# Pre-layernorm ReLU graph attention with residual, 16 batches, eight heads

A Trainium2 kernel in raw Bass, and a series of changes to it. Each change is traced through the code, then its result is given.

The kernel runs 16 batches through a software pipeline: a first slot, a `Fori` loop of two slots per trip and a last slot, so that batch b's attention overlaps the layer norm and projections of batch b+1. The vector engine makes layer-norm statistics, masks scores and takes their row extreme; GpSimd normalises, adds the residual bias and splits q and k into high and low parts, which DMAs on the sync queue stack along the contraction dimension. The tensor engine does projections, scores, transposes and mixing into PSUM, while the scalar engine evacuates PSUM and computes exponentials with row sums. Scores, masked scores and probabilities live in rings of four tiles, and several other buffers are doubled by batch parity. All ordering between engines is by explicit semaphores, most of whose wait counts are computed from the batch and tile index.

## The reference

~~~python
import numpy as np
import jax
import jax.numpy as jnp
def _softmax(x, axis=-1):
    return jax.nn.softmax(x, axis=axis)
def _gelu(x):
    return jax.nn.gelu(x, approximate=True)
def _silu(x):
    return jax.nn.silu(x)
def _sigmoid(x):
    return jax.nn.sigmoid(x)
def _layernorm(x, axis=-1, eps=1e-05):
    m = jnp.mean(x, axis=axis, keepdims=True)
    v = jnp.var(x, axis=axis, keepdims=True)
    return (x - m) / jnp.sqrt(v + eps)
def _scatter_add(tgt, idx, src, axis=0):
    return tgt.at[idx].add(src)
def _segment_sum(src, seg, n):
    return jax.ops.segment_sum(src, seg, n)
kernel_name = 'mk_adj_preln_d1_adj_r2_1a02b4'
def setup_inputs(seed: int=0):
    np.random.seed(seed)
    _w = jnp.asarray
    def _rec_inputs():
        import jax
        import jax.numpy as jnp
        _gk = jax.random.key(seed)
        x = -0.0002928 + 1 * jax.random.normal(jax.random.fold_in(_gk, 1), (16, 512, 256), jnp.float32)
        _a = jax.random.bernoulli(jax.random.fold_in(_gk, 2), 0.03125, (512, 512))
        _a = jnp.logical_or(_a, jnp.swapaxes(_a, -1, -2))
        _a = jnp.logical_or(_a, jnp.eye(512, dtype=bool))
        _af = _a.astype(jnp.float32)
        adj = _af
        return (x, adj)
    x, adj = _rec_inputs()
    def _L0_gnn_setup():
        import jax, jax.numpy as jnp
        import numpy as np
        B, N, D, H = (4, 1024, 256, 8)
        HD = D // H
        key = jax.random.key(seed)
        ks = jax.random.split(key, 10)
        x = jax.random.normal(ks[0], (B, N, D), dtype=jnp.float32)
        adj = (jax.random.uniform(ks[1], (N, N)) < 0.1).astype(jnp.float32)
        s = 1.0 / np.sqrt(D)
        Wq = jax.random.normal(ks[2], (D, D), dtype=jnp.float32) * s
        Wk = jax.random.normal(ks[3], (D, D), dtype=jnp.float32) * s
        Wv = jax.random.normal(ks[4], (D, D), dtype=jnp.float32) * s
        Wo = jax.random.normal(ks[5], (D, D), dtype=jnp.float32) * s
        bq = jnp.zeros((D,), jnp.float32)
        bk = jnp.zeros((D,), jnp.float32)
        bv = jnp.zeros((D,), jnp.float32)
        bo = jnp.zeros((D,), jnp.float32)
        return {'x': x, 'adj': adj, 'Wq': Wq, 'bq': bq, 'Wk': Wk, 'bk': bk, 'Wv': Wv, 'bv': bv, 'Wo': Wo, 'bo': bo}
    _L0_gnn_all = _L0_gnn_setup()
    _L0_gnn_in = {k: v for k, v in _L0_gnn_all.items() if k in ('Wq', 'bq', 'Wk', 'bk', 'Wv', 'bv', 'Wo', 'bo')}
    del _L0_gnn_all
    return {'x': x, 'adj': adj, 'L0_gnn_Wq': _L0_gnn_in['Wq'], 'L0_gnn_bq': _L0_gnn_in['bq'], 'L0_gnn_Wk': _L0_gnn_in['Wk'], 'L0_gnn_bk': _L0_gnn_in['bk'], 'L0_gnn_Wv': _L0_gnn_in['Wv'], 'L0_gnn_bv': _L0_gnn_in['bv'], 'L0_gnn_Wo': _L0_gnn_in['Wo'], 'L0_gnn_bo': _L0_gnn_in['bo']}
def reference(x, adj, L0_gnn_Wq, L0_gnn_bq, L0_gnn_Wk, L0_gnn_bk, L0_gnn_Wv, L0_gnn_bv, L0_gnn_Wo, L0_gnn_bo):
    import jax
    import jax.numpy as jnp
    def _L0_gnn_ref(x, adj, Wq, bq, Wk, bk, Wv, bv, Wo, bo):
        import jax, jax.numpy as jnp
        import numpy as np
        B, N, D, H = (4, 1024, 256, 8)
        HD = D // H
        b, n, d = x.shape
        q = (x @ Wq + bq).reshape(b, n, H, HD)
        k = (x @ Wk + bk).reshape(b, n, H, HD)
        v = (x @ Wv + bv).reshape(b, n, H, HD)
        scores = jnp.einsum('bqhd,bkhd->bhqk', q, k) / jnp.sqrt(jnp.float32(HD))
        scores = scores + (1.0 - adj)[None, None, :, :] * -1000000000.0
        attn = jax.nn.softmax(scores, axis=-1)
        out = jnp.einsum('bhqk,bkhd->bqhd', attn, v).reshape(b, n, d)
        return out @ Wo + bo
    h = jnp.maximum(_layernorm(x, axis=-1), 0.0)
    x = x + _L0_gnn_ref(h, adj, L0_gnn_Wq, L0_gnn_bq, L0_gnn_Wk, L0_gnn_bk, L0_gnn_Wv, L0_gnn_bv, L0_gnn_Wo, L0_gnn_bo)
    return x
_drawn_inputs = setup_inputs
def setup_inputs(seed=0):
    import zlib
    import numpy as np
    out = dict(_drawn_inputs(seed))
    spreads = {'L0_gnn_bq': (0.0, 0.8),
     'L0_gnn_bk': (0.0, 0.8),
     'L0_gnn_bv': (0.0, 0.1),
     'L0_gnn_bo': (0.0, 0.1)}
    factors = {}
    for name, (base, spread) in spreads.items():
        noise = np.random.default_rng([zlib.crc32(name.encode()), seed]).standard_normal(out[name].shape)
        drawn = base * np.exp(spread * noise) if base else spread * noise
        out[name] = jnp.asarray(drawn.astype(out[name].dtype))
    for name, factor in factors.items():
        out[name] = (out[name] * factor).astype(out[name].dtype)
    return out
~~~

## The kernel

This version passes the check below.

~~~python
from contextlib import ExitStack
import concourse.bass as bass
from concourse import mybir
ALU = mybir.AluOpType
ACT = mybir.ActivationFunctionType
F32 = mybir.dt.float32
F32R = mybir.dt.float32r
P = 128
HEADS = 8
GROUP = 4
EPS = 1e-5
BIG = 1e9
HUGE = 3.0e38
SCORES_AHEAD = 4
MASK_AHEAD = 3
EXP_AHEAD = 2
RING = 4
MIX_AT = 1
STATS_AT = (3, 4)
VARIANCE_AT = 5
RECIP_SUM_AT = (14, 30)
RECIP_AT = (18, 2)
ATTN_AT = (19, 3)
OUT_AT = (5, 7)
TURN_H_AT = (9, 11)
Q_AT = (12, 20)
K_AT = (14, 22)
V_AT = (24, 26)
def graph_attention(nc, x, adj, wq, bq, wk, bk, wv, bv, wo, bo, out):
    NB, N, D = x.shape
    HD = D // HEADS
    R = N // P
    C = D // P
    TILES = HEADS * R
    GRAINS = TILES // GROUP
    GT = GROUP * R
    SCALE = float(HD) ** -0.5
    assert HD == 32 and R == 4 and C == 2 and GROUP * HD == P and NB % 2 == 0
    x_rows = x.rearrange("b (p r) d -> b p r d", r=R)
    out_rows = out.rearrange("b (p r) d -> b p r d", r=R)
    with ExitStack() as ctx:
        def sb(name, shape, dt=F32):
            return ctx.enter_context(nc.sbuf_tensor(name, shape, dt))
        def psum(name, shape):
            return ctx.enter_context(nc.psum_tensor(name, shape, F32))
        def sem(name):
            return ctx.enter_context(nc.semaphore(name))
        ident = sb("ident", [P, P])
        minus_half = sb("minus_half", [P, R])
        mask = sb("mask", [P, R, N])
        w_q, w_k, w_v, w_o = (sb(n, [P, C, D]) for n in ("w_q", "w_k", "w_v", "w_o"))
        bias_q = sb("bias_q", [P, C])
        bias_qs = sb("bias_qs", [P, C])
        bias_k = sb("bias_k", [P, C])
        bias_v = sb("bias_v", [P, D])
        bias_o = sb("bias_o", [P, D])
        adj_in = sb("adj_in", [P, R, N])
        x_in = sb("x_in", [P, R, D])
        residual = sb("residual", [P, 2, R, D])
        bn = sb("bn", [P, R, 6])
        meanvar = sb("meanvar", [P, R, 2])
        variance = sb("variance", [P, R])
        rstd = sb("rstd", [P, R])
        h = sb("h", [P, R, D])
        hT = sb("hT", [P, C, N])
        full = sb("full", [P, 2, N])
        split = sb("split", [P, C, 4, N], F32R)
        stack = sb("stack", [P, 2, HEADS, 2, N], F32R)
        v = sb("v", [P, 2, R, D])
        masked = sb("masked", [P, RING, N])
        negmax = sb("negmax", [P, TILES])
        probs = sb("probs", [P, RING, N])
        sums = sb("sums", [P, 2, TILES])
        probsT = sb("probsT", [P, 2, GROUP, R, P])
        recip = sb("recip", [P, 2, GT])
        recip_wide = sb("recip_wide", [P, R, GROUP, HD])
        recipT = sb("recipT", [P, N])
        attnT = sb("attnT", [P, 2, N])
        y = sb("y", [P, R, D])
        ps_scores = psum("ps_scores", [P, RING, N])
        ps_turned = psum("ps_turned", [P, 2, R, P])
        ps_mixed = psum("ps_mixed", [P, R, P])
        ps_misc = psum("ps_misc", [P, N])
        const_loaded, bias_loaded = sem("const_loaded"), sem("bias_loaded")
        ident_made, bias_scaled, mask_made = sem("ident_made"), sem("bias_scaled"), sem("mask_made")
        x_loaded = sem("x_loaded")
        bn_made, meanvar_made = sem("bn_made"), sem("meanvar_made")
        variance_made, rstd_made = sem("variance_made"), sem("rstd_made")
        h_made, residual_made = sem("h_made"), sem("residual_made")
        hT_ready, hT_out_act, hT_out_dve = sem("hT_ready"), sem("hT_out_act"), sem("hT_out_dve")
        qk_ready, full_made, hi_made, split_made = sem("qk_ready"), sem("full_made"), sem("hi_made"), sem("split_made")
        stacked = [sem(f"stacked{g}") for g in range(2)]
        v_ready, v_made = sem("v_ready"), sem("v_made")
        scores_ready, masked_made, probs_made = sem("scores_ready"), sem("masked_made"), sem("probs_made")
        turned, turned_out_act, turned_out_dve = sem("turned"), sem("turned_out_act"), sem("turned_out_dve")
        mixed = sem("mixed")
        recip_made, recip_spread = sem("recip_made"), sem("recip_spread")
        recipT_ready, recipT_made = sem("recipT_ready"), sem("recipT_made")
        attnT_made, out_ready, y_made = sem("attnT_made"), sem("out_ready"), sem("y_made")
        y_stored = [sem(f"y_stored{i}") for i in range(2)]
        block = ctx.enter_context(nc.Block())
        def slots(eng, slot):
            slot(0, 0, True, False)
            with eng.Fori(0, NB // 2 - 1) as i:
                slot(i * 2 + 1, 1, False, False)
                slot(i * 2 + 2, 0, False, False)
            slot(NB - 1, 1, False, True)
        @block.sync
        def _(sp):
            def load_x(b):
                sp.dma_start(x_in[:], x_rows[b]).then_inc(x_loaded, 16)
            def stack_half(b, par, c):
                sp.wait_ge(split_made, b * 4 + 2 * c + 2)
                for j in range(GROUP):
                    for s, q_part, k_part in ((0, 0, 2), (1, 0, 3), (2, 1, 2), (3, 1, 3)):
                        src = split[HD * j:HD * j + HD, c, q_part:k_part + 1:k_part - q_part, :]
                        sp.dma_start(stack[HD * s:HD * s + HD, par, GROUP * c + j].bitcast(F32),
                                     src.bitcast(F32)).then_inc(stacked[c], 16)
            def store(b, half):
                sp.wait_ge(y_made, b * 2 + half + 1)
                sp.wait_ge(const_loaded, 64)
                sp.dma_start(out_rows[b][:, 2 * half:2 * half + 2, :],
                             y[:, 2 * half:2 * half + 2, :]).then_inc(y_stored[half], 16)
            def slot(b, par, first, last):
                if not last:
                    sp.wait_ge(residual_made, b + 1)
                    sp.wait_ge(const_loaded, 64)
                    load_x(b + 1)
                if not first:
                    store(b - 1, 0)
                    store(b - 1, 1)
                if not last:
                    if not first:
                        sp.wait_ge(scores_ready, b * TILES)
                        sp.wait_ge(const_loaded, 64)
                    stack_half(b + 1, 1 - par, 0)
                    stack_half(b + 1, 1 - par, 1)
            load_x(0)
            for dst, src in ((w_q, wq), (w_k, wk), (w_v, wv), (w_o, wo)):
                sp.dma_start(dst[:], src.rearrange("(c p) n -> p c n", p=P)).then_inc(const_loaded, 16)
            stack_half(0, 0, 0)
            stack_half(0, 0, 1)
            slots(sp, slot)
            store(NB - 1, 0)
            store(NB - 1, 1)
            sp.wait_ge(y_stored[0], 16 * NB)
            sp.wait_ge(y_stored[1], 16 * NB)
        @block.gpsimd
        def _(pool):
            def normalise(b):
                pool.wait_ge(meanvar_made, b * R + R)
                pool.wait_ge(bias_loaded, 80)
                pool.tensor_scalar(variance[:], meanvar[:, :, 1], EPS, None, ALU.add).then_inc(variance_made, 1)
                pool.wait_ge(variance_made, b + 1)
                pool.tensor_tensor(rstd[:], variance[:], minus_half[:], ALU.pow).then_inc(rstd_made, 1)
                pool.wait_ge(rstd_made, b + 1)
                if not isinstance(b, int) or b > 0:
                    pool.wait_ge(hT_ready, b * C)
                pool.wait_ge(bias_loaded, 80)
                for r in range(R):
                    pool.tensor_scalar(h[:, r], x_in[:, r], meanvar[:, r, 0:1], rstd[:, r:r + 1],
                                       ALU.subtract, ALU.mult).then_inc(h_made, 1)
            def add_residual(b, par, fresh):
                if not fresh:
                    pool.wait_ge(y_made, b * 2 - 2)
                pool.tensor_tensor(residual[:, par], x_in[:], bias_o[:].unsqueeze(1).to_broadcast([P, R, D]),
                                   ALU.add).then_inc(residual_made, 1)
            def split_parts(b, c, i):
                n = b * 4 + 2 * c + i + 1
                pool.wait_ge(full_made, n)
                if not isinstance(b, int) or b > 0:
                    pool.wait_ge(stacked[c], b * (256))
                hi, lo = split[:, c, 2 * i], split[:, c, 2 * i + 1]
                pool.wait_ge(bias_loaded, 80)
                pool.tensor_copy(hi, full[:, i]).then_inc(hi_made, 1)
                pool.wait_ge(hi_made, n)
                pool.tensor_tensor(lo, full[:, i], hi.bitcast(F32), ALU.subtract).then_inc(split_made, 1)
            def spread_recip(b, g, fresh):
                pool.wait_ge(recip_made, b * 2 + g + 1)
                if not fresh:
                    pool.wait_ge(recipT_ready, b * 2 + g)
                pool.wait_ge(bias_loaded, 80)
                pool.tensor_copy(recip_wide[:], recip[:, g].rearrange("p (r j) -> p r j", j=GROUP)
                                 .unsqueeze(3).to_broadcast([P, R, GROUP, HD])).then_inc(recip_spread, 1)
            def slot(b, par, first, last):
                if not first:
                    spread_recip(b - 1, 1, False)
                if not last:
                    normalise(b + 1)
                    add_residual(b + 1, 1 - par, first)
                    split_parts(b + 1, 0, 0)
                    split_parts(b + 1, 0, 1)
                spread_recip(b, 0, first)
                if not last:
                    split_parts(b + 1, 1, 0)
                    split_parts(b + 1, 1, 1)
            pool.memset(ident[:], 0.0).then_inc(ident_made, 1)
            pool.memset(minus_half[:], -0.5).then_inc(ident_made, 1)
            pool.wait_ge(ident_made, 2)
            pool.affine_select(out=ident[:], in_=ident[:], compare_op=ALU.not_equal, fill=1.0, base=0,
                               pattern=[[-1, P]], channel_multiplier=1).then_inc(ident_made, 1)
            pool.wait_ge(bias_loaded, 80)
            pool.tensor_scalar(bias_qs[:], bias_q[:], SCALE, None, ALU.mult).then_inc(bias_scaled, 1)
            normalise(0)
            for r in range(R):
                pool.tensor_scalar(mask[:, r].rearrange("p (k q) -> p k q", k=R),
                                   adj_in[:, r].rearrange("p (q k) -> p k q", k=R),
                                   1.0, BIG, ALU.subtract, ALU.mult).then_inc(mask_made, 1)
            add_residual(0, 0, True)
            for c in range(C):
                split_parts(0, c, 0)
                split_parts(0, c, 1)
            slots(pool, slot)
            spread_recip(NB - 1, 1, False)
        @block.scalar
        def _(act):
            def exponentials(b, par, u):
                t = b * TILES + u
                w = u % TILES
                act.wait_ge(masked_made, t + 1)
                if not isinstance(b, int) or t >= RING:
                    act.wait_ge(turned, t + 1 - RING)
                act.activation(probs[:, w % RING], masked[:, w % RING], ACT.Exp, scale=-1.0,
                               bias=negmax[:, w:w + 1],
                               accum_out=sums[:, par, w:w + 1]).then_inc(probs_made, 1)
            def take_turned(b, u, first):
                grain, j = u // GROUP, u % GROUP
                act.wait_ge(turned, b * TILES + u + 1)
                if not first or grain >= 2:
                    act.wait_ge(mixed, b * GRAINS + grain - 1)
                act.copy(probsT[:, grain % 2, j], ps_turned[:, u % 2]).then_inc(turned_out_act, 1)
            def take_hT(b):
                act.wait_ge(hT_ready, b * C + 1)
                act.activation(hT[:, 0], ps_misc[:], ACT.Relu).then_inc(hT_out_act, 1)
            def take_qk(b, c, i, fresh):
                act.wait_ge(qk_ready, b * 4 + 2 * c + i + 1)
                if not fresh:
                    act.wait_ge(split_made, b * 4 + 2 * c + i - 1)
                if i == 0:
                    act.activation(full[:, 0], ps_misc[:], ACT.Identity, scale=SCALE,
                                   bias=bias_qs[:, c:c + 1]).then_inc(full_made, 1)
                else:
                    act.activation(full[:, 1], ps_misc[:], ACT.Identity,
                                   bias=bias_k[:, c:c + 1]).then_inc(full_made, 1)
            def take_recipT(b, g, fresh):
                act.wait_ge(recipT_ready, b * 2 + g + 1)
                if not fresh:
                    act.wait_ge(attnT_made, b * 2 + g)
                act.copy(recipT[:], ps_misc[:]).then_inc(recipT_made, 1)
            def slot(b, par, first, last):
                for u in range(TILES):
                    ahead = u + EXP_AHEAD
                    if not last or ahead < TILES:
                        exponentials(b, par ^ (ahead >= TILES), ahead)
                    if u % 2 == 0:
                        take_turned(b, u, first)
                    if u == RECIP_AT[1] and not first:
                        take_recipT(b - 1, 1, False)
                    if u == RECIP_AT[0]:
                        take_recipT(b, 0, first)
                    if not last:
                        if u == TURN_H_AT[0]:
                            take_hT(b + 1)
                        for c in range(C):
                            if u == Q_AT[c] + 1:
                                take_qk(b + 1, c, 0, False)
                            if u == K_AT[c] + 1:
                                take_qk(b + 1, c, 1, False)
            act.dma_start(bias_q[:], bq.rearrange("(c p) -> p c", p=P), allow_slow_non_contiguous=True).then_inc(bias_loaded, 16)
            act.dma_start(bias_k[:], bk.rearrange("(c p) -> p c", p=P), allow_slow_non_contiguous=True).then_inc(bias_loaded, 16)
            act.dma_start(bias_v[:], bv.unsqueeze(0).to_broadcast([P, D])).then_inc(bias_loaded, 16)
            act.dma_start(bias_o[:], bo.unsqueeze(0).to_broadcast([P, D])).then_inc(bias_loaded, 16)
            act.dma_start(adj_in[:], adj.rearrange("(p r) k -> p r k", r=R)).then_inc(bias_loaded, 16)
            take_hT(0)
            act.wait_ge(bias_scaled, 1)
            act.wait_ge(bias_loaded, 80)
            for c in range(C):
                take_qk(0, c, 0, c == 0)
                take_qk(0, c, 1, c == 0)
            for u in range(EXP_AHEAD):
                exponentials(0, 0, u)
            slots(act, slot)
            take_recipT(NB - 1, 1, False)
        @block.vector
        def _(dve):
            def statistics(b, rows):
                if rows[0] == 0:
                    dve.wait_ge(x_loaded, b * 16 + 16)
                for r in rows:
                    dve.bn_stats(bn[:, r], x_in[:, r]).then_inc(bn_made, 1)
            def mean_and_variance(b):
                dve.wait_ge(bn_made, b * R + R)
                if not isinstance(b, int) or b > 0:
                    dve.wait_ge(h_made, b * R)
                dve.wait_ge(bias_loaded, 80)
                for r in range(R):
                    dve.bn_aggr(meanvar[:, r], bn[:, r]).then_inc(meanvar_made, 1)
            def mask_tile(b, u):
                t = b * TILES + u
                w = u % TILES
                r = w // GROUP % R
                dve.wait_ge(scores_ready, t + 1)
                if not isinstance(b, int) or t >= RING:
                    dve.wait_ge(probs_made, t + 1 - RING)
                dve.wait_ge(mask_made, R)
                dve.tensor_tensor_reduce(out=masked[:, w % RING], in0=ps_scores[:, w % RING],
                                         in1=mask[:, r], scale=-1.0, scalar=HUGE, op0=ALU.add,
                                         op1=ALU.min, accum_out=negmax[:, w:w + 1]).then_inc(masked_made, 1)
            def take_turned(b, u, first):
                grain, j = u // GROUP, u % GROUP
                dve.wait_ge(turned, b * TILES + u + 1)
                if not first or grain >= 2:
                    dve.wait_ge(mixed, b * GRAINS + grain - 1)
                dve.tensor_copy(probsT[:, grain % 2, j], ps_turned[:, u % 2]).then_inc(turned_out_dve, 1)
            def take_hT(b):
                dve.wait_ge(hT_ready, b * C + 2)
                dve.tensor_scalar(hT[:, 1], ps_misc[:], 0.0, None, ALU.max).then_inc(hT_out_dve, 1)
            def take_v(b, par, half):
                dve.wait_ge(v_ready, b * 2 + half + 1)
                dve.tensor_tensor(v[:, par, 2 * half:2 * half + 2], ps_misc[:].rearrange("p (r d) -> p r d", r=2),
                                  bias_v[:].unsqueeze(1).to_broadcast([P, 2, D]), ALU.add).then_inc(v_made, 1)
            def invert_sums(b, par, g, first):
                dve.wait_ge(probs_made, b * TILES + GT * (g + 1))
                if not first:
                    dve.wait_ge(recip_spread, b * 2 + g - 1)
                dve.reciprocal(recip[:, g], sums[:, par, GT * g:GT * g + GT]).then_inc(recip_made, 1)
            def divide(b, g):
                dve.wait_ge(mixed, b * GRAINS + R * (g + 1))
                dve.wait_ge(recipT_made, b * 2 + g + 1)
                dve.tensor_tensor(attnT[:, g], ps_mixed[:].rearrange("p r q -> p (r q)"), recipT[:],
                                  ALU.mult).then_inc(attnT_made, 1)
            def take_y(b, par, half, fresh):
                dve.wait_ge(out_ready, b * 2 + half + 1)
                dve.wait_ge(residual_made, b + 1)
                if not fresh:
                    dve.wait_ge(y_stored[half], b * 16)
                dve.tensor_tensor(y[:, 2 * half:2 * half + 2], ps_misc[:].rearrange("p (r d) -> p r d", r=2),
                                  residual[:, par, 2 * half:2 * half + 2], ALU.add).then_inc(y_made, 1)
            def slot(b, par, first, last):
                for u in range(TILES):
                    ahead = u + MASK_AHEAD
                    if not last or ahead < TILES:
                        mask_tile(b, ahead)
                    if u % 2 == 1:
                        take_turned(b, u, first)
                    for g in range(2):
                        if u == RECIP_SUM_AT[g]:
                            invert_sums(b, par, g, first)
                    if u == ATTN_AT[1] and not first:
                        divide(b - 1, 1)
                    if u == ATTN_AT[0]:
                        divide(b, 0)
                    for half in range(2):
                        if u == OUT_AT[half] and not first:
                            take_y(b - 1, 1 - par, half, isinstance(b, int) and b == 1)
                    if not last:
                        for half in range(2):
                            if u == STATS_AT[half]:
                                statistics(b + 1, (2 * half, 2 * half + 1))
                            if u == V_AT[half]:
                                take_v(b + 1, 1 - par, half)
                        if u == VARIANCE_AT:
                            mean_and_variance(b + 1)
                        if u == TURN_H_AT[1]:
                            take_hT(b + 1)
            statistics(0, range(R))
            mean_and_variance(0)
            take_hT(0)
            dve.wait_ge(bias_loaded, 80)
            take_v(0, 0, 0)
            take_v(0, 0, 1)
            for u in range(MASK_AHEAD):
                mask_tile(0, u)
            slots(dve, slot)
            divide(NB - 1, 1)
            take_y(NB - 1, 1, 0, False)
            take_y(NB - 1, 1, 1, False)
        @block.tensor
        def _(pe):
            def scores(b, par, u):
                t = b * TILES + u
                w = u % TILES
                g, r, j = w // GT, w // GROUP % R, w % GROUP
                if r == 0 and j == 0:
                    pe.wait_ge(stacked[g], (b + u // TILES) * 256 + 256)
                if not isinstance(b, int) or t >= RING:
                    pe.wait_ge(masked_made, t + 1 - RING)
                pe.matmul(ps_scores[:, w % RING], stack[:, par, GROUP * g + j, 0, r * P:r * P + P],
                          stack[:, par, GROUP * g + j, 1], start=True, stop=True).then_inc(scores_ready, 1)
            def turn(b, u, first):
                t = b * TILES + u
                pe.wait_ge(probs_made, t + 1)
                if not first or u >= 2:
                    before = b * (TILES // 2) + u // 2
                    pe.wait_ge(turned_out_act if u % 2 == 0 else turned_out_dve, before)
                for k in range(R):
                    last = pe.transpose(ps_turned[:, u % 2, k], probs[:, u % RING, k * P:k * P + P], ident[:])
                last.then_inc(turned, 1)
            def mix(b, par, grain, first):
                g, r = grain // R, grain % R
                pe.wait_ge(turned_out_act, b * (TILES // 2) + 2 * grain + 2)
                pe.wait_ge(turned_out_dve, b * (TILES // 2) + 2 * grain + 2)
                pe.wait_ge(v_made, b * 2 + 2)
                if r == 0 and not (first and g == 0):
                    pe.wait_ge(attnT_made, b * 2 + g)
                for k in range(R):
                    for j in range(GROUP):
                        head = GROUP * g + j
                        last = pe.matmul(ps_mixed[HD * j:HD * j + HD, r], v[:, par, k, head * HD:head * HD + HD],
                                         probsT[:, grain % 2, j, k], start=(k == 0), stop=(k == R - 1))
                last.then_inc(mixed, 1)
            def turn_recip(b, g):
                pe.wait_ge(recip_spread, b * 2 + g + 1)
                for r in range(R):
                    last = pe.transpose(ps_misc[:, r * P:r * P + P],
                                        recip_wide[:, r].rearrange("p j d -> p (j d)"), ident[:])
                last.then_inc(recipT_ready, 1)
            def project_out(b, half):
                pe.wait_ge(attnT_made, b * 2 + 2)
                for i in range(2):
                    r = 2 * half + i
                    for g in range(2):
                        last = pe.matmul(ps_misc[:, i * D:i * D + D], attnT[:, g, r * P:r * P + P], w_o[:, g],
                                         start=(g == 0), stop=(g == 1))
                last.then_inc(out_ready, 1)
            def turn_h(b, c):
                pe.wait_ge(h_made, b * R + R)
                for r in range(R):
                    last = pe.transpose(ps_misc[:, r * P:r * P + P], h[:, r, c * P:c * P + P], ident[:])
                last.then_inc(hT_ready, 1)
            def project_qk(b, w, half, c):
                m = pe.matmul(ps_misc[:], w[:, c, half * P:half * P + P], hT[:, c],
                              start=(c == 0), stop=(c == C - 1))
                if c == C - 1:
                    m.then_inc(qk_ready, 1)
            def project_v(b, half):
                for i in range(2):
                    r = 2 * half + i
                    for c in range(C):
                        last = pe.matmul(ps_misc[:, i * D:i * D + D], hT[:, c, r * P:r * P + P], w_v[:, c],
                                         start=(c == 0), stop=(c == C - 1))
                last.then_inc(v_ready, 1)
            def piece_of_last(b, u):
                if u == RECIP_AT[1]:
                    turn_recip(b, 1)
                if u == OUT_AT[0]:
                    pe.wait_ge(recipT_made, b * 2 + 2)
                    project_out(b, 0)
                if u == OUT_AT[1]:
                    pe.wait_ge(y_made, b * 2 + 1)
                    project_out(b, 1)
            def piece_of_next(b, u, first):
                if u == TURN_H_AT[0]:
                    if not first:
                        pe.wait_ge(y_made, b * 2 - 2)
                    turn_h(b, 0)
                if u == TURN_H_AT[1]:
                    pe.wait_ge(hT_out_act, b + 1)
                    turn_h(b, 1)
                if u == Q_AT[0]:
                    pe.wait_ge(hT_out_act, b + 1)
                    pe.wait_ge(hT_out_dve, b + 1)
                if u == K_AT[0]:
                    pe.wait_ge(full_made, b * 4 + 1)
                if u == K_AT[1]:
                    pe.wait_ge(full_made, b * 4 + 3)
                for half in range(2):
                    for c in range(C):
                        if u == Q_AT[half] + c:
                            project_qk(b, w_q, half, c)
                        if u == K_AT[half] + c:
                            project_qk(b, w_k, half, c)
                if u == V_AT[0]:
                    pe.wait_ge(full_made, b * 4 + 4)
                    project_v(b, 0)
                if u == V_AT[1]:
                    pe.wait_ge(v_made, b * 2 + 1)
                    project_v(b, 1)
            def slot(b, par, first, last):
                for u in range(TILES):
                    ahead = u + SCORES_AHEAD
                    if not last or ahead < TILES:
                        scores(b, par ^ (ahead >= TILES), ahead)
                    turn(b, u, first)
                    if u % GROUP == MIX_AT:
                        if u >= GROUP:
                            mix(b, par, u // GROUP - 1, first)
                        elif not first:
                            mix(b - 1, 1 - par, GRAINS - 1, False)
                    if not first:
                        if u == RECIP_AT[1]:
                            pe.wait_ge(v_made, b * 2 + 2)
                        piece_of_last(b - 1, u)
                    if u == RECIP_AT[0]:
                        if last:
                            pe.wait_ge(y_made, b * 2)
                        else:
                            pe.wait_ge(full_made, b * 4 + 4 + 2)
                        turn_recip(b, 0)
                    if not last:
                        if u == Q_AT[1]:
                            pe.wait_ge(recipT_made, b * 2 + 1)
                        if u == TURN_H_AT[0] and first:
                            pe.wait_ge(v_made, 2)
                        piece_of_next(b + 1, u, first)
            pe.wait_ge(ident_made, 3)
            pe.wait_ge(const_loaded, 64)
            for u in range(TILES):
                if u == Q_AT[1]:
                    pe.wait_ge(full_made, 2)
                piece_of_next(0, u, True)
            for u in range(SCORES_AHEAD):
                scores(0, 0, u)
            slots(pe, slot)
            mix(NB - 1, 1, GRAINS - 1, False)
            pe.wait_ge(recipT_made, NB * 2 - 1)
            for u in (RECIP_AT[1], *OUT_AT):
                piece_of_last(NB - 1, u)
_INS = ["x", "adj", "L0_gnn_Wq", "L0_gnn_bq", "L0_gnn_Wk", "L0_gnn_bk", "L0_gnn_Wv", "L0_gnn_bv",
        "L0_gnn_Wo", "L0_gnn_bo"]
def kernel(**inputs):
    import concourse.bacc as bacc
    import numpy as np
    from concourse.bass_utils import run_bass_kernel_spmd
    nc = bacc.Bacc("TRN2", target_bir_lowering=False, num_devices=1)
    arrays, args = {}, []
    for name in _INS:
        a = np.ascontiguousarray(inputs[name])
        arrays[f"in_{name}_dram"] = a
        args.append(nc.dram_tensor(f"in_{name}_dram", a.shape, mybir.dt.from_np(a.dtype), kind="ExternalInput").ap())
    shape = inputs["x"].shape
    args.append(nc.dram_tensor("out_0_dram", shape, F32, kind="ExternalOutput").ap())
    graph_attention(nc, *args)
    r = run_bass_kernel_spmd(nc, [arrays], core_ids=[0])
    return r.results[0]["out_0_dram"]
~~~

## The check

Each version is built for the chip and then run in the instruction-level simulator with its race detector on. The run must end, and the outputs must be finite and agree with the reference within bounds. A version can fail by a data race (a PSUM bank conflict among them), a semaphore race, a deadlock, NaN or inf, wrong values, a read of memory that it has not written, or a refusal by the build. The simulator fills memory that was never written with NaN and refuses most reads of bytes that still belong to an earlier tile.

## Change 1, to the kernel above

~~~diff
--- before.py
+++ after.py
@@ -149,14 +149,14 @@
         def _(pool):
             def normalise(b):
                 pool.wait_ge(meanvar_made, b * R + R)
-                pool.wait_ge(bias_loaded, 80)
+                pool.nop(nofuse=True)
                 pool.tensor_scalar(variance[:], meanvar[:, :, 1], EPS, None, ALU.add).then_inc(variance_made, 1)
                 pool.wait_ge(variance_made, b + 1)
                 pool.tensor_tensor(rstd[:], variance[:], minus_half[:], ALU.pow).then_inc(rstd_made, 1)
                 pool.wait_ge(rstd_made, b + 1)
                 if not isinstance(b, int) or b > 0:
                     pool.wait_ge(hT_ready, b * C)
-                pool.wait_ge(bias_loaded, 80)
+                pool.nop(nofuse=True)
                 for r in range(R):
                     pool.tensor_scalar(h[:, r], x_in[:, r], meanvar[:, r, 0:1], rstd[:, r:r + 1],
                                        ALU.subtract, ALU.mult).then_inc(h_made, 1)
@@ -171,7 +171,7 @@
                 if not isinstance(b, int) or b > 0:
                     pool.wait_ge(stacked[c], b * (256))
                 hi, lo = split[:, c, 2 * i], split[:, c, 2 * i + 1]
-                pool.wait_ge(bias_loaded, 80)
+                pool.nop(nofuse=True)
                 pool.tensor_copy(hi, full[:, i]).then_inc(hi_made, 1)
                 pool.wait_ge(hi_made, n)
                 pool.tensor_tensor(lo, full[:, i], hi.bitcast(F32), ALU.subtract).then_inc(split_made, 1)
@@ -179,7 +179,6 @@
                 pool.wait_ge(recip_made, b * 2 + g + 1)
                 if not fresh:
                     pool.wait_ge(recipT_ready, b * 2 + g)
-                pool.wait_ge(bias_loaded, 80)
                 pool.tensor_copy(recip_wide[:], recip[:, g].rearrange("p (r j) -> p r j", j=GROUP)
                                  .unsqueeze(3).to_broadcast([P, R, GROUP, HD])).then_inc(recip_spread, 1)
             def slot(b, par, first, last):
@@ -195,8 +194,7 @@
                     split_parts(b + 1, 1, 0)
                     split_parts(b + 1, 1, 1)
             pool.memset(ident[:], 0.0).then_inc(ident_made, 1)
-            pool.memset(minus_half[:], -0.5).then_inc(ident_made, 1)
-            pool.wait_ge(ident_made, 2)
+            pool.wait_ge(ident_made, 1)
             pool.affine_select(out=ident[:], in_=ident[:], compare_op=ALU.not_equal, fill=1.0, base=0,
                                pattern=[[-1, P]], channel_multiplier=1).then_inc(ident_made, 1)
             pool.wait_ge(bias_loaded, 80)
@@ -266,8 +264,8 @@
                                 take_qk(b + 1, c, 0, False)
                             if u == K_AT[c] + 1:
                                 take_qk(b + 1, c, 1, False)
-            act.dma_start(bias_q[:], bq.rearrange("(c p) -> p c", p=P), allow_slow_non_contiguous=True).then_inc(bias_loaded, 16)
-            act.dma_start(bias_k[:], bk.rearrange("(c p) -> p c", p=P), allow_slow_non_contiguous=True).then_inc(bias_loaded, 16)
+            act.dma_start(bias_q[:], bq.rearrange("(c p) -> p c", p=P)).then_inc(bias_loaded, 16)
+            act.dma_start(bias_k[:], bk.rearrange("(c p) -> p c", p=P)).then_inc(bias_loaded, 16)
             act.dma_start(bias_v[:], bv.unsqueeze(0).to_broadcast([P, D])).then_inc(bias_loaded, 16)
             act.dma_start(bias_o[:], bo.unsqueeze(0).to_broadcast([P, D])).then_inc(bias_loaded, 16)
             act.dma_start(adj_in[:], adj.rearrange("(p r) k -> p r k", r=R)).then_inc(bias_loaded, 16)
@@ -292,7 +290,7 @@
                 dve.wait_ge(bn_made, b * R + R)
                 if not isinstance(b, int) or b > 0:
                     dve.wait_ge(h_made, b * R)
-                dve.wait_ge(bias_loaded, 80)
+                dve.nop(nofuse=True)
                 for r in range(R):
                     dve.bn_aggr(meanvar[:, r], bn[:, r]).then_inc(meanvar_made, 1)
             def mask_tile(b, u):
@@ -302,7 +300,7 @@
                 dve.wait_ge(scores_ready, t + 1)
                 if not isinstance(b, int) or t >= RING:
                     dve.wait_ge(probs_made, t + 1 - RING)
-                dve.wait_ge(mask_made, R)
+                dve.nop(nofuse=True)
                 dve.tensor_tensor_reduce(out=masked[:, w % RING], in0=ps_scores[:, w % RING],
                                          in1=mask[:, r], scale=-1.0, scalar=HUGE, op0=ALU.add,
                                          op1=ALU.min, accum_out=negmax[:, w:w + 1]).then_inc(masked_made, 1)
@@ -369,6 +367,7 @@
             dve.wait_ge(bias_loaded, 80)
             take_v(0, 0, 0)
             take_v(0, 0, 1)
+            dve.wait_ge(mask_made, R)
             for u in range(MASK_AHEAD):
                 mask_tile(0, u)
             slots(dve, slot)
~~~

This change replaces several waits on `bias_loaded` and `mask_made` with nops or nothing, waits once for `mask_made` before the first `mask_tile`, and drops the `minus_half` memset and two `allow_slow_non_contiguous` arguments. Two things are to be checked: whether every reader of `minus_half` and every wait on `ident_made` is still served, and whether the `bias_q` and `bias_k` loads are accepted by the build as written.

In `normalise` the line `pool.tensor_tensor(rstd[:], variance[:], minus_half[:], ALU.pow)` stays, and with its memset gone no line writes `minus_half`. `ident_made` now receives one increment from the memset of `ident` and one from `affine_select`, two in all. The GpSimd wait for 1 is served, while `pe.wait_ge(ident_made, 3)` is not. This place holds two faults, an unwritten operand and a tensor engine that never starts, and both need a running kernel to show.

`bq` is 256 consecutive floats. `bq.rearrange("(c p) -> p c", p=P)` makes 128 rows at step 1 and, as last dimension, 2 elements at step 128. The page "DMA: Bandwidth & Descriptors" of the Trainium skill says that a strided last dimension lowers to one descriptor per element, here 256 of 4 bytes. `allow_slow_non_contiguous=True` was the explicit permission for such a pattern. Without it the `bias_q` load is rejected while the scalar block is traced, and `bias_k` has the same shape. The build stops there, before either run-time fault can be met.

Verdict: the build refuses it.

Result: the version was refused by the build.

~~~text
ValueError: Your last dimension for in_L0_gnn_bq_dram ap.ap=[[1, 128], [128, 2]] isn't contiguous! This results in O(n) DMAs for 1 element each. Fix or silence with `dma_start(..., allow_slow_non_contiguous=True)` or `with nc.allow_non_contiguous_dma(reason=...)`, which add [1, 1] padding
  line 532, in kernel: graph_attention(nc, *args)
  line 213, in graph_attention: @block.scalar
  line 267, in _: act.dma_start(bias_q[:], bq.rearrange("(c p) -> p c", p=P)).then_inc(bias_loaded, 16)
~~~

## Change 2, to the kernel above

~~~diff
--- before.py
+++ after.py
@@ -149,14 +149,14 @@
         def _(pool):
             def normalise(b):
                 pool.wait_ge(meanvar_made, b * R + R)
-                pool.wait_ge(bias_loaded, 80)
+                pool.nop(nofuse=True)
                 pool.tensor_scalar(variance[:], meanvar[:, :, 1], EPS, None, ALU.add).then_inc(variance_made, 1)
                 pool.wait_ge(variance_made, b + 1)
                 pool.tensor_tensor(rstd[:], variance[:], minus_half[:], ALU.pow).then_inc(rstd_made, 1)
                 pool.wait_ge(rstd_made, b + 1)
                 if not isinstance(b, int) or b > 0:
                     pool.wait_ge(hT_ready, b * C)
-                pool.wait_ge(bias_loaded, 80)
+                pool.nop(nofuse=True)
                 for r in range(R):
                     pool.tensor_scalar(h[:, r], x_in[:, r], meanvar[:, r, 0:1], rstd[:, r:r + 1],
                                        ALU.subtract, ALU.mult).then_inc(h_made, 1)
@@ -171,7 +171,7 @@
                 if not isinstance(b, int) or b > 0:
                     pool.wait_ge(stacked[c], b * (256))
                 hi, lo = split[:, c, 2 * i], split[:, c, 2 * i + 1]
-                pool.wait_ge(bias_loaded, 80)
+                pool.nop(nofuse=True)
                 pool.tensor_copy(hi, full[:, i]).then_inc(hi_made, 1)
                 pool.wait_ge(hi_made, n)
                 pool.tensor_tensor(lo, full[:, i], hi.bitcast(F32), ALU.subtract).then_inc(split_made, 1)
@@ -179,7 +179,7 @@
                 pool.wait_ge(recip_made, b * 2 + g + 1)
                 if not fresh:
                     pool.wait_ge(recipT_ready, b * 2 + g)
-                pool.wait_ge(bias_loaded, 80)
+                pool.nop(nofuse=True)
                 pool.tensor_copy(recip_wide[:], recip[:, g].rearrange("p (r j) -> p r j", j=GROUP)
                                  .unsqueeze(3).to_broadcast([P, R, GROUP, HD])).then_inc(recip_spread, 1)
             def slot(b, par, first, last):
@@ -292,7 +292,7 @@
                 dve.wait_ge(bn_made, b * R + R)
                 if not isinstance(b, int) or b > 0:
                     dve.wait_ge(h_made, b * R)
-                dve.wait_ge(bias_loaded, 80)
+                dve.nop(nofuse=True)
                 for r in range(R):
                     dve.bn_aggr(meanvar[:, r], bn[:, r]).then_inc(meanvar_made, 1)
             def mask_tile(b, u):
@@ -302,7 +302,7 @@
                 dve.wait_ge(scores_ready, t + 1)
                 if not isinstance(b, int) or t >= RING:
                     dve.wait_ge(probs_made, t + 1 - RING)
-                dve.wait_ge(mask_made, R)
+                dve.nop(nofuse=True)
                 dve.tensor_tensor_reduce(out=masked[:, w % RING], in0=ps_scores[:, w % RING],
                                          in1=mask[:, r], scale=-1.0, scalar=HUGE, op0=ALU.add,
                                          op1=ALU.min, accum_out=negmax[:, w:w + 1]).then_inc(masked_made, 1)
~~~

This change replaces waits on `bias_loaded` in `normalise`, `split_parts`, `spread_recip` and `mean_and_variance`, and the wait on `mask_made` in `mask_tile`, with nops. Two things are to be checked: whether the waits left in `mask_tile` order its read of `mask` after the GpSimd writes, and whether an earlier wait on `bias_loaded` covers every GpSimd read of the loaded buffers.

`mask_tile` keeps `dve.wait_ge(scores_ready, t + 1)`. The first score matmul waits for `stacked[0]` at 256, which is 16 DMAs of 16, and those are issued after `sp.wait_ge(split_made, b * 4 + 2 * c + 2)`, a count of 2 here. GpSimd issues its four `mask` writes before any `split_parts`. The page "GPSIMD Engine Reference" of the Trainium skill states that a core starts the next instruction once its share of the current one is finished, and that an instruction completes only when all eight cores are done. A completed split therefore implies four completed mask writes, and `mask` is never written again. The read stays ordered.

Five DMAs of 16 bring `bias_loaded` to 80. GpSimd reads three of their targets: `bias_q`, `adj_in` and `bias_o`. The kept `pool.wait_ge(bias_loaded, 80)` stands before the `bias_qs` computation, hence before all three reads. The functions that lost a `bias_loaded` wait read only `meanvar`, `minus_half`, `variance`, `rstd`, `x_in`, `full`, `split`, `recip` and `bn`, none of them a target, so the removed `bias_loaded` waits protected nothing.

Verdict: it passes the check.

Result: the version passed the check.

## Change 3, on top of change 2

~~~diff
--- before.py
+++ after.py
@@ -179,7 +179,7 @@
                 pool.wait_ge(recip_made, b * 2 + g + 1)
                 if not fresh:
                     pool.wait_ge(recipT_ready, b * 2 + g)
-                pool.nop(nofuse=True)
+                pool.wait_ge(bias_loaded, 80)
                 pool.tensor_copy(recip_wide[:], recip[:, g].rearrange("p (r j) -> p r j", j=GROUP)
                                  .unsqueeze(3).to_broadcast([P, R, GROUP, HD])).then_inc(recip_spread, 1)
             def slot(b, par, first, last):
@@ -195,8 +195,7 @@
                     split_parts(b + 1, 1, 0)
                     split_parts(b + 1, 1, 1)
             pool.memset(ident[:], 0.0).then_inc(ident_made, 1)
-            pool.memset(minus_half[:], -0.5).then_inc(ident_made, 1)
-            pool.wait_ge(ident_made, 2)
+            pool.wait_ge(ident_made, 1)
             pool.affine_select(out=ident[:], in_=ident[:], compare_op=ALU.not_equal, fill=1.0, base=0,
                                pattern=[[-1, P]], channel_multiplier=1).then_inc(ident_made, 1)
             pool.wait_ge(bias_loaded, 80)
@@ -369,6 +368,7 @@
             dve.wait_ge(bias_loaded, 80)
             take_v(0, 0, 0)
             take_v(0, 0, 1)
+            dve.wait_ge(mask_made, R)
             for u in range(MASK_AHEAD):
                 mask_tile(0, u)
             slots(dve, slot)
~~~

This change restores the `bias_loaded` wait in `spread_recip`, removes the memset of `minus_half` with its increment, lowers the GpSimd wait on `ident_made` to 1, and waits for `mask_made` once before the first `mask_tile`. Two things are to be checked: whether `ident_made` reaches the count that the tensor engine waits for, and whether `minus_half` is written before `normalise` reads it.

`ident_made` is incremented by the memset of `ident` and by `affine_select`, two in all. `pool.wait_ge(ident_made, 1)` is satisfied by the first. The tensor engine still opens with `pe.wait_ge(ident_made, 3)`, and no other line adds to this semaphore, so that engine would never pass its first wait.

`normalise` still executes `pool.tensor_tensor(rstd[:], variance[:], minus_half[:], ALU.pow)`, and the removed memset was the only writer of `minus_half`. To reach that line at batch 0, GpSimd needs `bias_loaded` at 80 from five scalar-queue DMAs, `meanvar_made` at 4 from four `bn_aggr`, and its own `variance_made` at 1. The `bn_aggr` need `x_loaded` at 16 from the first sync DMA. The wait on `hT_ready` is skipped for `b` equal to 0 and comes later in any case.

None of these needs the tensor engine. GpSimd therefore reads the never-written `minus_half` while other engines can still advance, and this fault is met before the stalled tensor engine could leave everything waiting. On a chip the exponent would be whatever those bytes held.

Verdict: it reads memory that it has not written, or goes out of bounds.

Result: the version read memory that it had not written, or went out of bounds.

~~~text
RuntimeError: Attempt to read data for sbuf tensor minus_half (id: 7) accessed memory that's uninitialized
~~~

## Change 4, to the kernel above

~~~diff
--- before.py
+++ after.py
@@ -149,14 +149,14 @@
         def _(pool):
             def normalise(b):
                 pool.wait_ge(meanvar_made, b * R + R)
-                pool.wait_ge(bias_loaded, 80)
+                pool.nop(nofuse=True)
                 pool.tensor_scalar(variance[:], meanvar[:, :, 1], EPS, None, ALU.add).then_inc(variance_made, 1)
                 pool.wait_ge(variance_made, b + 1)
                 pool.tensor_tensor(rstd[:], variance[:], minus_half[:], ALU.pow).then_inc(rstd_made, 1)
                 pool.wait_ge(rstd_made, b + 1)
                 if not isinstance(b, int) or b > 0:
                     pool.wait_ge(hT_ready, b * C)
-                pool.wait_ge(bias_loaded, 80)
+                pool.nop(nofuse=True)
                 for r in range(R):
                     pool.tensor_scalar(h[:, r], x_in[:, r], meanvar[:, r, 0:1], rstd[:, r:r + 1],
                                        ALU.subtract, ALU.mult).then_inc(h_made, 1)
@@ -292,7 +292,7 @@
                 dve.wait_ge(bn_made, b * R + R)
                 if not isinstance(b, int) or b > 0:
                     dve.wait_ge(h_made, b * R)
-                dve.wait_ge(bias_loaded, 80)
+                dve.nop(nofuse=True)
                 for r in range(R):
                     dve.bn_aggr(meanvar[:, r], bn[:, r]).then_inc(meanvar_made, 1)
             def mask_tile(b, u):
@@ -369,6 +369,7 @@
             dve.wait_ge(bias_loaded, 80)
             take_v(0, 0, 0)
             take_v(0, 0, 1)
+            dve.wait_ge(mask_made, R)
             for u in range(MASK_AHEAD):
                 mask_tile(0, u)
             slots(dve, slot)
~~~

This change replaces the `bias_loaded` waits in `normalise` and `mean_and_variance` with nops and adds a wait on `mask_made` before the first `mask_tile`. Two things are to be checked: whether the remaining waits in those two functions order every access to `bn`, `meanvar`, `rstd` and `x_in`, and whether `mask_made` can reach `R` without work that the vector engine issues after the added wait.

`bn_stats` follows the `x_loaded` wait, and `bn_aggr` follows `bn_made` at `b * R + R`. `normalise` waits for `meanvar_made` at the same count, then for its own `variance_made` and `rstd_made`. In the other direction, `bn_aggr` of batch b waits for `h_made` at 4b, so the four `h` writes of batch b-1 have finished reading `meanvar` and `rstd`. Every `load_x` after the one for batch 0 stands behind a wait for `residual_made`; `add_residual` follows those `h` writes on GpSimd, whose instructions complete only when all eight cores, each working in order, are done, per the GPSIMD page of the Trainium skill. A new `x_in`, and hence new `bn_stats`, come after every old reader. Neither function reads a buffer that `bias_loaded` guards, so the place holds.

`mask_made` rises four times on GpSimd after `normalise(0)`. That call needs `meanvar_made` at 4, from `mean_and_variance(0)`, which the vector engine issues before the added wait. The mask writes need `bias_loaded` at 80, from scalar-queue DMAs issued before any scalar wait. Nothing behind the added wait feeds the count of 4, so it passes, and every `mask_tile` keeps its own wait too.

Verdict: it passes the check.

Result: the version passed the check.

## Change 5, on top of change 2

~~~diff
--- before.py
+++ after.py
@@ -118,13 +118,13 @@
                                      src.bitcast(F32)).then_inc(stacked[c], 16)
             def store(b, half):
                 sp.wait_ge(y_made, b * 2 + half + 1)
-                sp.wait_ge(const_loaded, 64)
                 sp.dma_start(out_rows[b][:, 2 * half:2 * half + 2, :],
                              y[:, 2 * half:2 * half + 2, :]).then_inc(y_stored[half], 16)
             def slot(b, par, first, last):
                 if not last:
+                    sp.wait_ge(h_made, b * R + R)
                     sp.wait_ge(residual_made, b + 1)
-                    sp.wait_ge(const_loaded, 64)
+                    sp.wait_ge(meanvar_made, b * R + R)
                     load_x(b + 1)
                 if not first:
                     store(b - 1, 0)
@@ -369,6 +369,7 @@
             dve.wait_ge(bias_loaded, 80)
             take_v(0, 0, 0)
             take_v(0, 0, 1)
+            dve.wait_ge(mask_made, R)
             for u in range(MASK_AHEAD):
                 mask_tile(0, u)
             slots(dve, slot)
~~~

This change drops the `const_loaded` waits from `store` and from before `load_x`, adds waits on `h_made` and `meanvar_made` before `load_x`, and waits for `mask_made` once before the first `mask_tile`. Two things are to be checked: whether every reader of `x_in` has finished before `load_x` overwrites it, and whether the single `mask_made` wait orders all later reads of `mask`.

`x_in` of batch b has nine readers: four `bn_stats` on the vector engine, four `tensor_scalar` into `h` and one `add_residual` on GpSimd. Before `load_x(b + 1)` the sync engine waits for `h_made` at 4b+4, which is all four `h` writes, and for `residual_made` at b+1, which is the add. It also waits for `meanvar_made` at 4b+4. Those `bn_aggr` are issued after `dve.wait_ge(bn_made, b * R + R)`, so all four `bn_stats` are complete. All nine readers have finished. The dropped `const_loaded` waits covered only weight loads, which the tensor engine guards by its own `pe.wait_ge(const_loaded, 64)`; `store` reads `y` after `y_made`.

GpSimd makes four writes to `mask`, each adding 1 to `mask_made` on completion, and no later line writes `mask`. `dve.wait_ge(mask_made, R)` requires 4 and precedes the first `mask_tile` in the vector engine's own stream, so every later read stands behind it, the loop's included. The writes need `normalise(0)`, whose `meanvar_made` count of 4 comes from vector work issued before this wait, so it passes.

Verdict: it passes the check.

Result: the version passed the check.
